# A cross-check of the expert loop's F32R token transpose against a plain fp32 transpose

A Trainium2 kernel in raw Bass, reviewed for correctness before it was run.

## The reference

~~~python
import numpy as np
import jax
import jax.numpy as jnp
def _softmax(x, axis=-1):
    return jax.nn.softmax(x, axis=axis)
def _gelu(x):
    return jax.nn.gelu(x, approximate=True)
def _silu(x):
    return jax.nn.silu(x)
def _sigmoid(x):
    return jax.nn.sigmoid(x)
def _layernorm(x, axis=-1, eps=1e-05):
    m = jnp.mean(x, axis=axis, keepdims=True)
    v = jnp.var(x, axis=axis, keepdims=True)
    return (x - m) / jnp.sqrt(v + eps)
def _scatter_add(tgt, idx, src, axis=0):
    return tgt.at[idx].add(src)
def _segment_sum(src, seg, n):
    return jax.ops.segment_sum(src, seg, n)
kernel_name = 'mk_xattn_ffn_d1_seqx_r4_265f0b'
def setup_inputs(seed: int=0):
    np.random.seed(seed)
    _w = jnp.asarray
    def _rec_inputs():
        import jax
        import jax.numpy as jnp
        _rk = jax.random.key(seed)
        x = 7.22e-05 + 1 * jax.random.normal(jax.random.fold_in(_rk, 1), (8, 112, 512), jnp.float32)
        _lenS = 112 - jax.random.randint(jax.random.fold_in(_rk, 7), (8,), 0, max(1, 112 // 4) + 1, jnp.int32)
        _lenS2 = 375 - jax.random.randint(jax.random.fold_in(_rk, 8), (8,), 0, max(1, 375 // 4) + 1, jnp.int32)
        _ctx_512P = jax.random.normal(jax.random.fold_in(_rk, 11), (8, 16, 128), jnp.float32)
        _ctx_512c = jax.random.dirichlet(jax.random.fold_in(_rk, 511), 0.3 * jnp.ones((16,), jnp.float32), (8, 375))
        _ctx_512t = jnp.einsum('bsk,bkd->bsd', _ctx_512c, _ctx_512P)
        _ctx_512t = _ctx_512t * jax.lax.rsqrt(jnp.mean(jnp.square(_ctx_512t)) + 1e-12) * 0.953939
        ctx_512 = -0.000514642 + 1.00011 * (_ctx_512t + 0.3 * jax.random.normal(jax.random.fold_in(_rk, 611), (8, 375, 128), jnp.float32))
        return (x, ctx_512)
    x, ctx_512 = _rec_inputs()
    def _L0_xattn_setup():
        import jax, jax.numpy as jnp
        import numpy as np
        B, S, H, NH, L = (2, 512, 512, 16, 128)
        HD = H // NH
        key = jax.random.key(seed)
        k1, k2, k3, k4, k5 = jax.random.split(key, 5)
        scale = 0.02
        return {'q': jax.random.normal(k1, (B, S, H), dtype=jnp.float32), 'latent_kv': jax.random.normal(k2, (B, S, L), dtype=jnp.float32), 'Wq': jax.random.normal(k3, (H, H), dtype=jnp.float32) * scale, 'Wkv_expand': jax.random.normal(k4, (2 * H, L), dtype=jnp.float32) * scale, 'Wout': jax.random.normal(k5, (H, H), dtype=jnp.float32) * scale}
    _L0_xattn_all = _L0_xattn_setup()
    _L0_xattn_in = {k: v for k, v in _L0_xattn_all.items() if k in ('Wq', 'Wkv_expand', 'Wout')}
    del _L0_xattn_all
    def _L0_ffn_setup():
        import jax, jax.numpy as jnp
        import numpy as np
        TOP_K = 2
        key = jax.random.key(seed)
        ks = jax.random.split(key, 6)
        B, S, H, F, E = (1, 512, 512, 352, 8)
        Fs = 2 * F
        std = jnp.float32(0.02)
        return {'hidden_states': jax.random.normal(ks[0], (B, S, H), jnp.float32), 'gate_weight': jax.random.normal(ks[1], (E, H), jnp.float32) * std, 'gate_up_weights': jax.random.normal(ks[2], (E, 2 * F, H), jnp.float32) * std, 'down_weights': jax.random.normal(ks[3], (E, H, F), jnp.float32) * std, 'shared_gate_up': jax.random.normal(ks[4], (2 * Fs, H), jnp.float32) * std, 'shared_down': jax.random.normal(ks[5], (H, Fs), jnp.float32) * std}
    _L0_ffn_all = _L0_ffn_setup()
    _L0_ffn_in = {k: v for k, v in _L0_ffn_all.items() if k in ('gate_weight', 'gate_up_weights', 'down_weights', 'shared_gate_up', 'shared_down')}
    del _L0_ffn_all
    return {'x': x, 'ctx_512': ctx_512, 'L0_xattn_Wq': _L0_xattn_in['Wq'], 'L0_xattn_Wkv_expand': _L0_xattn_in['Wkv_expand'], 'L0_xattn_Wout': _L0_xattn_in['Wout'], 'L0_ffn_gate_weight': _L0_ffn_in['gate_weight'], 'L0_ffn_gate_up_weights': _L0_ffn_in['gate_up_weights'], 'L0_ffn_down_weights': _L0_ffn_in['down_weights'], 'L0_ffn_shared_gate_up': _L0_ffn_in['shared_gate_up'], 'L0_ffn_shared_down': _L0_ffn_in['shared_down']}
def reference(x, ctx_512, L0_xattn_Wq, L0_xattn_Wkv_expand, L0_xattn_Wout, L0_ffn_gate_weight, L0_ffn_gate_up_weights, L0_ffn_down_weights, L0_ffn_shared_gate_up, L0_ffn_shared_down):
    import jax
    import jax.numpy as jnp
    def _L0_xattn_ref(q, latent_kv, Wq, Wkv_expand, Wout):
        import jax, jax.numpy as jnp
        import numpy as np
        B, S, H, NH, L = (2, 512, 512, 16, 128)
        HD = H // NH
        b, sq, _ = q.shape
        sk = latent_kv.shape[1]
        qp = q @ Wq.T
        kv = latent_kv @ Wkv_expand.T
        k, v = jnp.split(kv, 2, axis=-1)
        qh = qp.reshape(b, sq, NH, HD).transpose(0, 2, 1, 3)
        kh = k.reshape(b, sk, NH, HD).transpose(0, 2, 1, 3)
        vh = v.reshape(b, sk, NH, HD).transpose(0, 2, 1, 3)
        inv_sqrt_d = 1.0 / jnp.sqrt(jnp.float32(HD))
        scores = jnp.einsum('bhqd,bhkd->bhqk', qh, kh) * inv_sqrt_d
        causal = jnp.tril(jnp.ones((sq, sk), dtype=bool))
        scores = jnp.where(causal, scores, jnp.finfo(scores.dtype).min)
        attn = jax.nn.softmax(scores, axis=-1)
        out = jnp.einsum('bhqk,bhkd->bhqd', attn, vh)
        out = out.transpose(0, 2, 1, 3).reshape(b, sq, H)
        return out @ Wout.T
    def _L0_ffn_ref(hidden_states, gate_weight, gate_up_weights, down_weights, shared_gate_up, shared_down):
        import jax, jax.numpy as jnp
        import numpy as np
        TOP_K = 2
        B, S, H = hidden_states.shape
        E, twoF, _ = gate_up_weights.shape
        F = twoF // 2
        T = B * S
        x = hidden_states.reshape(T, H)
        logits = x @ gate_weight.T
        scores = jax.nn.softmax(logits, axis=-1)
        topk_w, topk_idx = jax.lax.top_k(scores, TOP_K)
        combine = jnp.zeros((T, E), x.dtype).at[jnp.arange(T)[:, None], topk_idx].add(topk_w)
        gu = jnp.einsum('th,efh->tef', x, gate_up_weights)
        act = jax.nn.silu(gu[..., :F]) * gu[..., F:]
        y = jnp.einsum('tef,te,ehf->th', act, combine, down_weights)
        Fs = shared_gate_up.shape[0] // 2
        sgu = x @ shared_gate_up.T
        sact = jax.nn.silu(sgu[:, :Fs]) * sgu[:, Fs:]
        y = y + sact @ shared_down.T
        return y.reshape(B, S, H)
    x = x + _L0_xattn_ref(_layernorm(x, axis=-1), ctx_512, L0_xattn_Wq, L0_xattn_Wkv_expand, L0_xattn_Wout)
    x = x + _L0_ffn_ref(_layernorm(x, axis=-1), L0_ffn_gate_weight, L0_ffn_gate_up_weights, L0_ffn_down_weights, L0_ffn_shared_gate_up, L0_ffn_shared_down)
    return x
_drawn_inputs = setup_inputs
def setup_inputs(seed=0):
    import zlib
    import numpy as np
    out = dict(_drawn_inputs(seed))
    spreads = {}
    factors = {'L0_xattn_Wq': 8.0,
     'L0_ffn_gate_weight': 5.505,
     'L0_ffn_gate_up_weights': 4.622,
     'L0_ffn_down_weights': 4.645,
     'L0_ffn_shared_gate_up': 3.661,
     'L0_ffn_shared_down': 3.662}
    for name, (base, spread) in spreads.items():
        noise = np.random.default_rng([zlib.crc32(name.encode()), seed]).standard_normal(out[name].shape)
        drawn = base * np.exp(spread * noise) if base else spread * noise
        out[name] = jnp.asarray(drawn.astype(out[name].dtype))
    for name, factor in factors.items():
        out[name] = (out[name] * factor).astype(out[name].dtype)
    return out
~~~

## The kernel before

This version passed the check below.

Parts that the change does not touch are left out, as marked.

~~~python
import numpy as np
import concourse.bass as bass
from concourse import mybir
from concourse.alu_op_type import AluOpType as ALU
ACT = mybir.ActivationFunctionType
F32 = mybir.dt.float32
U32 = mybir.dt.uint32
I32 = mybir.dt.int32
F32R = mybir.dt.float32r
AX = mybir.AxisListType
P = 128
LN_EPS = 1e-5
MASKED = -3.0e38
class SbufMap:
    def __init__(self, nc):
        self.nc = nc
        self.at = -(-nc.sbuf_base // 32) * 32
    def region(self, nbytes):
        start, self.at = self.at, self.at + -(-nbytes // 32) * 32
        assert self.at <= self.nc.sbuf_usable_end, self.at
        return start
    def tensor(self, name, shape, dtype=F32):
# ... lines 23 to 29 left out
def build(nc, x, ctxT, wqT, wkvT, woT, gateT, guT, dnT, sguT, sdnT, out):
    NB, SQ, H = x.shape
    L = ctxT.shape[0]
    C = H // P
    HD = 32
    NH = H // HD
    R = P // HD
    E = guT.shape[0]
    F = dnT.shape[1]
    FS = sdnT.shape[0]
    T = NB * SQ
    TOPK = 2
    NT = (TOPK * T + E * (P - 1)) // P
    BLK = 4
    NBLK = NB // BLK
    W = BLK * SQ
    NX = T // P
    XB = (BLK, NX - BLK)
    X0 = (0, BLK)
    XC = tuple(slice(X0[t] * P, (X0[t] + XB[t]) * P) for t in range(NBLK))
    WX = tuple(n * P for n in XB)
    RING = 2 * P
    assert NX * P == T and NX == 7
    FK = [(k, min(P, F - k)) for k in range(0, F, P)]
    FSK = [(k, min(P, FS - k)) for k in range(0, FS, P)]
    NJ = len(FSK)
    ND = NJ - 1
    assert all(w == P for _, w in FSK[:ND]) and FSK[ND][1] == P // 2
    SCALE = float(np.float32(1.0) / np.sqrt(np.float32(HD)))
    assert L == P and NT == 21 and NB == 8 and R == 4
    m = SbufMap(nc)
    GU, DN = C * 2 * F, len(FK) * H
# ... lines 62 to 90 left out
    SD_BUF = (0, 1, 2, 0, 2, 1)
# ... lines 92 to 102 left out
    for k, cursor in enumerate((att, [x2T_at, x2T_at + 4 * C * T])):
        xnT.append(tuple(m.inside(cursor, f"xnT{k}_{part}", [P, C, WX[k]], F32R) for part in ("hi", "lo")))
    qT = m.inside(att, "qT", [P, C, T])
    kT = [m.inside(att, f"kT{i}", [P, C, W]) for i in range(NBLK)]
    v_sb = m.inside(att, "v_sb", [SQ, H])
    score_at = [sg_end + 4 * 2 * H, shared_end - 4 * 2 * H]
    RP = 2
# ... lines 110 to 113 left out
    probT = [m.inside(att, f"probT{r}", [SQ, C, SQ]) for r in range(R)]
    oT = (nc.alloc_sbuf_tensor_at("oT_hi", [P, C, RING], F32R, offset=act0_at),
          m.inside(score_at, "oT_lo", [P, C, RING], F32R))
    x2T = (nc.alloc_sbuf_tensor_at("x2T_hi", [P, C, T], F32R, offset=x2T_at),
           nc.alloc_sbuf_tensor_at("x2T_lo", [P, C, T], F32R, offset=wq_at))
    keep = [att[0], wq_at]
    keep_from = keep[0]
    XW = H + 8
    x2n = m.inside(keep, "x2n", [P, NX, XW])
    token = x2n[:, :, H:H + 1].bitcast(I32)
    weight = x2n[:, :, H + 1]
    dn_end = [w_exp_at + 4 * (E * GU + (e + 1) * DN) for e in range(E)]
    n_early = sum(end <= keep_from for end in dn_end)
    n_late = sum(end > wq_at for end in dn_end)
    loop = [x2T_at, x2T_at + 4 * C * T]
    pair = lambda cursor, name, shape: tuple(m.inside(cursor, f"{name}_{part}", shape, F32R) for part in ("hi", "lo"))
    xsT = pair(loop, "xsT", [P, C, P])
    silu_e = m.inside(loop, "silu_e", [P, F])
    act_e = m.inside(loop, "act_e", [P, F])
    actT_split = pair(loop, "actT_split", [P, P])
    actT_plain = m.inside(loop, "actT_plain", [P, len(FK) - 1, P])
    y_sb = [m.inside(loop, f"y_sb{i}", [P, H]) for i in range(2)]
    parts = [shared_at, shared_end]
    gu_parts = m.inside(parts, "gu_parts", [P, C, 2, 2 * F], F32R)
    gu2 = tuple(gu_parts[:, :, part, :] for part in range(2))
    assert parts[0] <= act_at
    dn2 = pair(parts, "dn", [P, H])
    sb = lambda name, shape, dtype=F32: m.inside(small, name, shape, dtype)
    xs_in = sb("xs_in", [P, XW])
    no_row = nc.alloc_sbuf_tensor_at("no_row", [P, XW], F32, offset=act_p_at)
    ident_f = sb("ident_f", [P, P], F32R)
    negmax = sb("negmax", [SQ, R, C])
    rowsum = sb("rowsum", [SQ, R, C])
    rrow = sb("rrow", [SQ, R, C])
    bn1, mv1, var1, rstd1 = (m.inside(score_at, n, [P, NX, k]) for n, k in (("bn1", 6), ("mv1", 2), ("var1", 1), ("rstd1", 1)))
    bn2, mv2, var2, rstd2 = (sb(n, [P, NX, k]) for n, k in (("bn2", 6), ("mv2", 2), ("var2", 1), ("rstd2", 1)))
    minus_half = sb("minus_half", [P, 1])
    sb = lambda name, shape, dtype=F32: m.inside(keep, name, shape, dtype)
    tri = sb("tri", [P, P])
    ones = sb("ones", [P, P])
    down8 = sb("down8", [P, NX, E])
    below = sb("below", [P, E, E])
    thresh = sb("thresh", [P, E, T // P])
    tile_no = sb("tile_no", [1, NT, E])
    rt = lambda name: sb(name, [P, NX, E])
    logit, pexp, prb, eq, cand, oh1, oh2, prb2 = (rt(n) for n in "logit pexp prb eq cand oh1 oh2 prb2".split())
    rv = lambda name: sb(name, [P, NX])
    lmax, lsum, lrec, first1, first2 = (rv(n) for n in "lmax lsum lrec first1 first2".split())
    picked = sb("picked", [P, NX + 1, E])
    before = sb("before", [P, NX + 1, E])
    count = sb("count", [P, E])
    overs = sb("over", [P, E, T // P])
    tiles = sb("tiles", [P, E])
    tilesb = sb("tilesb", [P, E, E])
    base = sb("base", [P, E])
    rank = rt("rank")
    slot = rt("slot")
    slot1 = rt("slot1")
    slot2 = rt("slot2")
    slot_i = m.inside(small, "slot_i", [P, TOPK, NX], U32)
    started = sb("started", [1, NT, E])
    eid_f = sb("eid_f", [1, NT])
    eid = m.inside(small, "eid", [1, NT], I32)
    second_w = m.inside(small, "second_w", [P, NX])
    dest = m.inside(small, "dest", [P, NT, 2], U32)
    bank = [nc.alloc_psum_tensor(f"bank{i}", [P, 512], F32) for i in range(8)]
    S = bank[0:4]
    A, B, CC, D = bank[4:8]
    xs_dram = nc.dram_tensor("xs_dram", [NT * P, XW], F32, kind="Internal")
    def ring_parts(b):
        at = b * SQ % RING
        first = min(SQ, RING - at)
        parts = [(slice(at, at + first), slice(0, first))]
        if first < SQ:
            parts.append((slice(0, SQ - first), slice(first, SQ)))
        return parts
    names = (
        "x0 x0b xrest wq wkv wo wgate ctx0 ctx1 wsg0 wsg1 wsd0 wsd1 wsd2 we we_late "
        "const zt sel zero idf "
        "ctx_hi ctx_lo wkv_hi wkv_lo wkv_lo2 wq_hi wq_lo wq_lo2 wo_hi wo_lo wg_hi wg_lo wsg_hi wsg_lo wsd_hi wsd_lo "
        "bs1 st1 rs1a rs1b xn T1 xnT_hi xnT_lo Q QT K KT V Vs "
        "pmask S ms mask exp rr prob prob3 PT probT O oT_hi oT_lo "
        "op x1 bs2 st2 rs2a rs2b x2n T2 x2T_hi x2T_lo "
        "lgT lgs lg rt rtc lexp trip rank rk pos scat1 w2 scat2 tok ysum0 dest "
        "sg ssil sact sact_hi sact_lo sdn sres "
        "xin Tx xs_hi xs_lo gu_hi gu_lo dn_hi dn_lo eg esil eact Ta aT_hi aT_lo aT edn_split edn ey yst").split()
    s = {n: nc.alloc_semaphore(f"s_{n}") for n in names}
    with nc.Block() as block:
        @block.sync
        def _(sp):
            tiles_of = lambda dram, n0, n1: dram[n0 * P:n1 * P, :].rearrange("(n p) d -> p n d", p=P)
            x_rows = x.rearrange("b q d -> (b q) d")
            def load_ctx(k):
                at = slice(k * BLK, (k + 1) * BLK)
                sp.dma_start(ctx[:, at, :], ctxT[:, at, 0:SQ]).then_inc(s[f"ctx{k}"], 16)
            load_ctx(0)
            sp.dma_start(xres[:, 0, :], x_rows[0:P, :]).then_inc(s["x0"], 16)
            sp.dma_start(w_kv[:, :], wkvT).then_inc(s["wkv"], 16)
            sp.dma_start(xres[:, 1:BLK, :], tiles_of(x_rows, 1, BLK)).then_inc(s["x0b"], 16)
            sp.dma_start(w_q[:, :, :], wqT.rearrange("(c p) d -> p c d", p=P)).then_inc(s["wq"], 16)
            sp.dma_start(xres[:, BLK:NX, :], tiles_of(x_rows, BLK, NX)).then_inc(s["xrest"], 16)
            load_ctx(1)
            def load_sg(j):
                k, w = FSK[j]
                for n in range(2):
                    sp.dma_start(w_sg[j % 2][:, :, n * w:(n + 1) * w], sguT[:, :, n * FS + k:n * FS + k + w])\
# ... lines 220 to 229 left out
            load_sd(1)
            sp.wait_ge(s["zt"], 2)
            sp.dma_start(xs_dram[:, :].rearrange("(n p) d -> p n d", p=P),
                         no_row[:, :].unsqueeze(1).to_broadcast([P, NT, XW])).then_inc(s["zero"], 16)
            sp.dma_start(out[T:T + P, :], no_row[:, 0:H]).then_inc(s["ysum0"], 16)
            def load_gu(e, sem):
# ... lines 236 to 250 left out
            def load_x(i):
                sp.dma_start(xs_in[:, 0:H], xs_dram[bass.ds(i * P, P), 0:H]).then_inc(s["xin"], 16)
            for e in range(0, 2):
                load_gu(e, s["we"])
# ... lines 255 to 275 left out
            sp.dma_start(dest[:, :, :], xs_dram[:, H:H + 2].bitcast(U32).rearrange("(n p) o -> p n o", p=P),
                         allow_slow_non_contiguous=True).then_inc(s["dest"], 16)
            sp.wait_ge(s["sg"], NBLK * NJ)
            for e in range(E - n_late, E):
                load_dn(e, s["we_late"])
            sp.wait_ge(s["Tx"], 1)
            load_x(1)
            def start_sum(n0, n1):
                sp.dma_start(tiles_of(out, n0, n1), xres[:, n0:n1, :]).then_inc(s["ysum0"], 16)
            sp.wait_ge(s["sres"], NX * ND - XB[1] + 1)
            start_sum(0, BLK + 1)
            sp.wait_ge(s["Tx"], 2)
            load_x(2)
            sp.wait_ge(s["sres"], NX * ND)
            start_sum(BLK + 1, NX)
            with sp.Fori(3, NT) as i:
                sp.wait_ge(s["Tx"], i)
                load_x(i)
            sp.wait_ge(s["yst"], 16 * NT)
            sp.wait_ge(s["ysum0"], 16 * 3)
        @block.gpsimd
        def _(pool):
            cnt = [0]
            def own(ins):
                cnt[0] += 1
                ins.then_inc(s["sel"], 1)
                pool.wait_ge(s["sel"], cnt[0])
            own(pool.memset(ident[:, :], 0.0))
            pool.affine_select(out=ident[:, :], in_=ident[:, :], compare_op=ALU.not_equal, fill=1.0, base=0,
                               pattern=[[-1, P]], channel_multiplier=1).then_inc(s["const"], 1)
            pool.memset(minus_half[:, :], -0.5).then_inc(s["const"], 1)
            pool.memset(no_row[:, :], 0.0).then_inc(s["zt"], 1)
            pool.wait_ge(s["zt"], 1)
            pool.iota(no_row[:, H:H + 1].bitcast(I32), [[0, 1]], base=T, channel_multiplier=1).then_inc(s["zt"], 1)
            own(pool.memset(mask[:, :, :], 0.0))
            pool.affine_select(out=mask[:, :, :], in_=mask[:, :, :], compare_op=ALU.is_ge, fill=MASKED, base=0,
                               pattern=[[0, C], [-1, SQ]], channel_multiplier=1).then_inc(s["const"], 1)
            pool.wait_ge(s["const"], 3)
            def normalised(b, r):
                pool.wait_ge(s["rr"], R * b + r + 1)
# ... lines 316 to 318 left out
            def rstd(n, stats, var, rs, mv, own_sem, done):
                pool.wait_ge(s[stats], n + 1)
                pool.tensor_scalar(var[:, n, :], mv[:, n, 1:2], LN_EPS, 1.0, ALU.add, ALU.mult).then_inc(s[own_sem], 1)
                pool.wait_ge(s[own_sem], n + 1)
                pool.tensor_tensor(rs[:, n, :], var[:, n, :], minus_half[:, :], ALU.pow).then_inc(s[done], 1)
# ... lines 324 to 351 left out
            own(pool.iota(tile_no[:, :, :], [[1, NT], [0, E]], base=0, channel_multiplier=0,
                          allow_small_or_imprecise_dtypes=True))
            pool.memset(before[:, 0:1, :], 0.0).then_inc(s["const"], 1)
            own(pool.memset(x2n[:, :, H:XW], 0.0))
            pool.iota(token, [[P, NX], [0, 1]], base=0, channel_multiplier=1).then_inc(s["tok"], 1)
            def apply2(n):
                pool.wait_ge(s["rs2b"], n + 1)
                pool.tensor_scalar(x2n[:, n, 0:H], xres[:, n, :], mv2[:, n, 0:1], rstd2[:, n, :],
                                   ALU.subtract, ALU.mult).then_inc(s["x2n"], 1)
            for n in range(NB):
                if n >= 3:
# ... lines 363 to 366 left out
            for n in (NX - 2, NX - 1):
                rstd(n, "st2", var2, rstd2, mv2, "rs2a", "rs2b")
            pool.wait_ge(s["zero"], 16)
            pool.wait_ge(s["x2n"], NX)
            pool.wait_ge(s["pos"], 2)
# ... lines 372 to 384 left out
            for i in range(NT):
# ... lines 386 to 388 left out
                pool.indirect_dma_start(
                    out=out[:, :], out_offset=bass.IndirectOffsetOnAxis(ap=dest[:, i, 0:1], axis=0),
                    in_=y_sb[i % 2][:, :], in_offset=None, compute_op=ALU.add).then_inc(s["yst"], 16)
        @block.tensor
        def _(pe):
            def transposes(dst, src):
                for c in range(C):
                    ins = pe.transpose(dst[:, c * P:(c + 1) * P], src[:, c * P:(c + 1) * P], ident[:, :])
                return ins
            def product(dst, terms, start=True, stop=True, first=0, last=None):
                passes = [(a[i], b[j]) for a, b in terms for i, j in ((1, 0), (0, 1), (0, 0))]
                for n, (a, b) in list(enumerate(passes))[first:last]:
# ... lines 401 to 458 left out
            def keep_busy(banks, times):
                with pe.Fori(0, times):
                    for b in banks:
                        pe.transpose(b[:, 0:P], ident[:, :], ident[:, :])
            pe.wait_ge(s["const"], 1)
            keep_busy((A, B, CC, D), 6)
            t1(0, S[0])
# ... lines 466 to 490 left out
            def fill(j):
# ... lines 492 to 494 left out
                if j >= 2:
                    pe.wait_ge(s["oT_hi"], 1)
                    pe.wait_ge(s["oT_lo"], 1)
                k_proj(1, j, CC)
            for b in range(NB):
                if b + 1 < NB:
# ... lines 501 to 509 left out
                for r in range(R):
# ... lines 511 to 520 left out
                    if r == 1 and b >= 3:
                        t2(b - 3, CC)
                    if r == 3 and b >= 2:
                        out_proj(b - 2, 7, 9)
# ... lines 525 to 528 left out
                    if r == 0:
                        pe.wait_ge(s["Vs"], b + 1)
                    if r >= 2:
                        pe.wait_ge(s["probT"], R * b + r - 1)
                    for c in range(C):
                        ins = pe.transpose((A, B)[r % 2][0:SQ, c * SQ:(c + 1) * SQ], prob[r][:, c, :],
                                           ident[0:SQ, 0:SQ])
                    ins.then_inc(s["PT"], 1)
                if b >= 2:
                    out_proj(b - 2, 9, 3 * C)
                pe.wait_ge(s["KT"], C + 2 if b == 0 else C * NBLK)
                if b >= 3:
                    pe.wait_ge(s["x2T_hi"], b - 2)
                    pe.wait_ge(s["x2T_lo"], b - 2)
                for h in range(NH):
                    r, c = h % R, h // R
                    if c == 0:
                        pe.wait_ge(s["probT"], R * b + r + 1)
                    ins = pe.matmul(CC[HD * r:HD * (r + 1), c * SQ:(c + 1) * SQ], v_sb[:, h * HD:(h + 1) * HD],
                                    probT[r][:, c, :], start=True, stop=True)
                ins.then_inc(s["O"], 1)
                if b + 1 < NB:
                    v_proj(b + 1)
            shared_gu(0, 0, (1,))
            t2(NX - 2, B)
            pe.wait_ge(s["x1"], NX - 1)
            out_proj(NX - 1, 0, 3 * C)
            def t_x(i):
                pe.wait_ge(s["xin"], 16 * i + 16)
                pe.wait_ge(s["idf"], 1)
                for c in range(C):
                    ins = pe.transpose(S[2][:, c * P:(c + 1) * P].bitcast(F32R),
                                       xs_in[:, c * P:(c + 1) * P].bitcast(F32R), ident_f[:, :])
                ins.then_inc(s["Tx"], 1)
            out_bank = (B, CC, D, A)
            def shared_down(j, t, tiles=slice(None)):
                pe.wait_ge(s["wsd_hi"], j + 1)
                pe.wait_ge(s["wsd_lo"], j + 1)
                pe.wait_ge(s["sact_hi"], NBLK * j + t + 1)
                pe.wait_ge(s["sact_lo"], NBLK * j + t + 1)
                for i in range(XB[t])[tiles]:
                    if t > 0:
                        pe.wait_ge(s["sres"], NX * j + i + 1)
                    elif j > 0:
                        pe.wait_ge(s["sres"], NX * (j - 1) + i + 1 + (BLK if i < XB[1] else 0))
                    if i == BLK - 1 and j == 0:
                        pe.wait_ge(s["rt"], 1)
                    if i == BLK - 1 and j == 1:
                        pe.wait_ge(s["rk"], 2)
                    n = X0[t] + i
                    ins = product(out_bank[i][:, :], [(both(act_s2[t], every, slice(i * P, (i + 1) * P)),
                                                       both(w_sd2[SD_BUF[j]], every, every))], stop=j < ND - 1)
                    if j == ND - 1:
                        cols = slice(n * P, (n + 1) * P)
                        pe.wait_ge(s["wsd_hi"], NJ)
                        pe.wait_ge(s["wsd_lo"], NJ)
                        pe.wait_ge(s["sact_hi"], NBLK * ND + t + 1)
                        pe.wait_ge(s["sact_lo"], NBLK * ND + t + 1)
                        pe.matmul(out_bank[i][:, :], act_p[:, cols], w_sd2[SD_BUF[ND]][1][:, :], start=False, stop=False)
                        ins = pe.matmul(out_bank[i][:, :], act_p[:, cols], w_sd2[SD_BUF[ND]][0][:, :], start=False, stop=True)
                    ins.then_inc(s["sdn"], 1)
            def logits(t):
                product((CC, D)[t][0:E, 0:WX[t]], [(both(w_gate2, every, c, every), both(x2T, every, c, XC[t]))
                                                   for c in range(C)]).then_inc(s["lgT"], 1)
            pe.wait_ge(s["oT_lo"], NB)
# ... lines 594 to 607 left out
            for n in range(NX):
                ins = pe.transpose(A[:, n * E:(n + 1) * E], lgT[:, n * P:(n + 1) * P], ident[0:E, 0:E])
            ins.then_inc(s["lg"], 1)
            shared_down(0, 0)
# ... lines 612 to 615 left out
            pe.wait_ge(s["sres"], BLK)
            pe.matmul(A[:, 0:NX * E], tri[:, :], picked[:, 0:NX, :], start=True, stop=False)
            pe.matmul(A[:, 0:NX * E], ones[:, :], before[:, 0:NX, :], start=False, stop=True).then_inc(s["rank"], 1)
            pe.matmul(A[:, NX * E:(NX + 1) * E], ones[:, :], before[:, NX, :], start=True, stop=True)\
                .then_inc(s["rank"], 1)
            shared_down(1, 0)
# ... lines 622 to 634 left out
            def gate_up(i, chunks=range(C)):
                pe.wait_ge(s["xs_hi"], i + 1)
                pe.wait_ge(s["xs_lo"], i + 1)
                for c in chunks:
                    pe.wait_ge(s["gu_hi"], C * i + c + 1)
                    pe.wait_ge(s["gu_lo"], C * i + c + 1)
                    for n, (x_, w_) in enumerate(((0, 1), (0, 0), (1, 0))):
                        for dst, f0 in ((S[0], 0), (S[1], F)):
                            ins = pe.matmul(dst[:, 0:F], xsT[x_][:, c, :], gu2[w_][:, c, f0:f0 + F],
                                            start=c == 0 and n == 0, stop=c == C - 1 and n == 2)
                    ins.then_inc(s["eg"], 1)
            def expert(i):
                return pe.value_load(eid[0:1, bass.ds(i, 1)], min_val=0, max_val=E - 1)
            def down(i, e):
                pe.wait_ge(s["aT_hi"], i + 1)
                pe.wait_ge(s["aT_lo"], i + 1)
                pe.wait_ge(s["dn_hi"], i + 1)
                pe.wait_ge(s["dn_lo"], i + 1)
                product(A[:, :], [(both(actT_split, every, every), both(dn2, every, every))], stop=False).then_inc(s["edn_split"], 1)
                pe.wait_ge(s["aT"], i + 1)
                for k, (_, w) in list(enumerate(FK))[1:]:
                    ins = pe.matmul(A[:, :], actT_plain[0:w, k - 1, :], w_dn[0:w, bass.ds(e * DN + k * H, H)],
                                    start=False, stop=k == len(FK) - 1)
                ins.then_inc(s["edn"], 1)
            def last_down(i, e):
                for half, bank_ in enumerate((A, D)):
# ... lines 661 to 663 left out
                    for k, (_, w) in list(enumerate(FK))[1:]:
                        pe.matmul(bank_[:, 0:H // 2], actT_plain[0:w, k - 1, :], w_dn[0:w, bass.ds(e * DN + (k * H + at), H // 2)],
                                  start=k == 1, stop=False)
                    for what in ("aT_hi", "aT_lo", "dn_hi", "dn_lo"):
                        pe.wait_ge(s[what], i + 1)
                    product(bank_[:, 0:H // 2], [(both(actT_split, every, every), both(dn2, every, cols))], start=False)\
                        .then_inc(s["edn"], 1)
            def fill_with_transposes(bank_, times):
                for _ in range(times):
                    pe.transpose(bank_[:, 0:P], ident[:, :], ident[:, :])
            def t_act(i):
                pe.wait_ge(s["eact"], i + 1)
                for k, (f0, w) in enumerate(FK):
                    ins = pe.transpose((S[3] if k == 0 else B)[0:w, k * P:(k + 1) * P], act_e[:, f0:f0 + w], ident[:, :])
                ins.then_inc(s["Ta"], 1)
            gate_up(0)
            t_x(1)
            shared_down(ND - 1, 1, slice(XB[1] - 1, None))
            pe.wait_ge(s["sres"], NX * ND - XB[1] + 1)
            t_act(0)
            gate_up(1)
            t_x(2)
            pe.wait_ge(s["pos"], 3)
            pe.wait_ge(s["we"], 16 * (3 * E - 2 * n_late))
            pe.wait_ge(s["we_late"], 16 * 2 * n_late)
            down(0, expert(0))
            t_act(1)
            with pe.Fori(2, NT - 1) as i:
                e = expert(i - 1)
                gate_up(i)
                t_x(i + 1)
                pe.wait_ge(s["ey"], i - 1)
                down(i - 1, e)
                t_act(i)
            e_last = [expert(i) for i in (NT - 2, NT - 1)]
            gate_up(NT - 1, range(1))
            pe.wait_ge(s["ey"], NT - 2)
            down(NT - 2, e_last[0])
            gate_up(NT - 1, range(1, C))
            pe.wait_ge(s["sres"], NX * ND)
            fill_with_transposes(CC, 8)
            t_act(NT - 1)
            fill_with_transposes(CC, 5)
            pe.wait_ge(s["ey"], NT - 1)
            last_down(NT - 1, e_last[1])
        @block.scalar
        def _(act):
            def copy_out(dst, src, sem):
                act.activation(dst, src, ACT.Copy).then_inc(s[sem], 1)
            def as_chunks(b, w=SQ, p=P):
                return b[0:p, 0:C * w].rearrange("p (c q) -> p c q", c=C)
            def hi(dst, src, sem):
                copy_out(dst, src, sem)
            def put_xnT(n, bank_):
                act.wait_ge(s["T1"], n + 1)
                at = n % BLK * P
                hi(xnT[n // BLK][0][:, :, at:at + P], as_chunks(bank_, P), "xnT_hi")
            def put_qT(k, j, bank_):
                act.wait_ge(s["Q"], C * k + j + 1)
# ... lines 723 to 729 left out
            def put_x2T(n, bank_):
                act.wait_ge(s["T2"], n + 1)
                hi(x2T[0][:, :, n * P:(n + 1) * P], as_chunks(bank_, P), "x2T_hi")
            def sg_hi(j):
                act.wait_ge(s[f"wsg{j % 2}"], 32 * (j // 2 + 1))
# ... lines 735 to 748 left out
            def put_pT(b, r):
                act.wait_ge(s["PT"], R * b + r + 1)
                copy_out(probT[r][:, :, :], as_chunks((A, B)[r % 2], p=SQ), "probT")
            def put_oT(b):
                parts = ring_parts(b)
# ... lines 754 to 849 left out
            for j in range(2, NJ):
# ... lines 851 to 856 left out
                if j + 1 < NJ:
                    sd_hi(j + 1)
            def xs_hi(i):
                act.wait_ge(s["Tx"], i + 1)
                hi(xsT[0][:, :, :], as_chunks(S[2], w=P), "xs_hi")
            def expert(i):
                return act.value_load(eid[0:1, i:i + 1], min_val=0, max_val=E - 1)
            def gu_hi(e, i, c, first=False):
                if not first:
                    act.wait_ge(s["eg"], C * (i - 1) + c + 1)
# ... lines 867 to 935 left out
        def _(dve):
# ... lines 937 to 940 left out
            def apply(n, dst, mv, rs, ready, done):
                dve.wait_ge(s[ready], n + 1)
                dve.tensor_scalar(dst, xres[:, n, :], mv[:, n, 0:1], rs[:, n, :],
                                  ALU.subtract, ALU.mult).then_inc(s[done], 1)
            def lo(parts, src, hi_sem, value, sem, at):
                dve.wait_ge(s[hi_sem], value)
                hi_, lo_ = (t[at] for t in parts)
                dve.tensor_tensor(lo_, src, hi_.bitcast(F32), ALU.subtract).then_inc(s[sem], 1)
            def as_chunks(b, w=SQ):
                return b[:, 0:C * w].rearrange("p (c q) -> p c q", c=C)
            def stats1(n):
# ... lines 952 to 959 left out
            def add_attention(n):
                dve.wait_ge(s["op"], n + 1)
                dve.tensor_tensor(xres[:, n, :], xres[:, n, :], D[:, :], ALU.add).then_inc(s["x1"], 1)
                dve.wait_ge(s["x1"], n + 1)
                stats(n, bn2, mv2, "bs2", "st2")
# ... lines 965 to 974 left out
            def masked(b, r):
                dve.wait_ge(s["S"], R * b + r + 1)
                scores = S[r][0:SQ, 0:C * SQ].rearrange("p (c k) -> p c k", c=C)
                if r >= RP:
                    dve.tensor_tensor(score[r][:, :, :], scores, mask[:, :, :], ALU.add).then_inc(s["ms"], 1)
                    dve.wait_ge(s["ms"], (R - RP) * b + r - RP + 1)
                    scores = score[r][:, :, :]
                dve.tensor_reduce(negmax[:, r, :], scores, AX.X, ALU.max, negate=True).then_inc(s["mask"], 1)
            def normalised(b, r):
                dve.wait_ge(s["exp"], R * b + r + 1)
# ... lines 985 to 992 left out
            def put_qT(j):
                dve.wait_ge(s["Q"], C + j + 1)
                dve.tensor_scalar(qT[:, j, XC[1]], D[:, 0:WX[1]], SCALE, None, ALU.mult).then_inc(s["QT"], 1)
            def put_kT(j):
                dve.wait_ge(s["K"], C + j + 1)
                dve.tensor_copy(kT[1][:, j, :], CC[:, 0:W]).then_inc(s["KT"], 1)
            def put_v(n):
                dve.wait_ge(s["V"], n + 1)
# ... lines 1001 to 1029 left out
            for n in range(2, BLK):
                xnT_lo(n, S[n])
            dve.wait_ge(s["const"], 3)
            dve.tensor_copy(ident_r[:, :], ident[0:SQ, 0:SQ]).then_inc(s["pmask"], 1)
            dve.tensor_copy(mask_r[:, :, :], mask[:, :, :]).then_inc(s["pmask"], 1)
            dve.tensor_copy(ident_f[:, :], ident[:, :]).then_inc(s["idf"], 1)
            ctx_lo(1)
            dve.wait_ge(s["xrest"], 16)
# ... lines 1038 to 1090 left out
            def shared_act(j, t):
# ... lines 1092 to 1097 left out
                to = act_s[t] if j < ND else silu_s[t]
                dve.tensor_tensor(to[0:w, :], up, silu_s[t][0:w, :], ALU.mult).then_inc(s["sact"], 1)
                if j < ND:
                    lo(act_s2[t], act_s[t][:, :], "sact_hi", n + 1, "sact_lo", (whole, whole))
# ... lines 1102 to 1128 left out
            dve.wait_ge(s["lg"], 1)
            dve.wait_ge(s["const"], 4)
            dve.wait_ge(s["tok"], 1)
            lg = A[:, 0:NX * E].rearrange("p (n e) -> p n e", e=E)
            link(dve.tensor_reduce(lmax[:, :], lg, AX.X, ALU.max))
            dve.tensor_tensor(logit[:, :, :], lg, over_e(lmax[:, :]), ALU.subtract).then_inc(s["rt"], 1)
            dve.wait_ge(s["lexp"], 1)
            link(dve.tensor_reduce(lsum[:, :], pexp[:, :, :], AX.X, ALU.add))
            link(dve.reciprocal(lrec[:, :], lsum[:, :]))
            link(dve.tensor_tensor(prb[:, :, :], pexp[:, :, :], over_e(lrec[:, :]), ALU.mult))
            pick(prb, weight, first1, oh1)
            link(dve.scalar_tensor_tensor(out=prb2[:, :, :], in0=oh1[:, :, :], scalar=-2.0, in1=prb[:, :, :],
                                          op0=ALU.mult, op1=ALU.add))
            pick(prb2, second_w[:, :], first2, oh2)
            link(dve.tensor_tensor(picked[:, 0:NX, :], oh1[:, :, :], oh2[:, :, :], ALU.add))
            for n in range(NX):
                last = dve.tensor_tensor(before[:, n + 1, :], before[:, n, :], picked[:, n, :], ALU.add)
                if n < NX - 1:
                    link(last)
# ... lines 1148 to 1158 left out
            link(dve.tensor_tensor(overs[:, :, :], count[:, :].unsqueeze(2).to_broadcast([P, E, T // P]),
                                   thresh[:, :, :], ALU.is_gt))
            link(dve.tensor_reduce(tiles[:, :], overs[:, :, :], AX.X, ALU.add))
            link(dve.tensor_tensor(tilesb[:, :, :], tiles[:, :].unsqueeze(1).to_broadcast([P, E, E]),
                                   below[:, :, :], ALU.mult))
            link(dve.tensor_reduce(base[:, :], tilesb[:, :, :], AX.X, ALU.add))
            link(dve.scalar_tensor_tensor(out=slot[:, :, :], in0=base[:, :].unsqueeze(1).to_broadcast([P, NX, E]),
                                          scalar=float(P), in1=rank[:, :, :],
                                          op0=ALU.mult, op1=ALU.add))
            link(dve.tensor_tensor(slot1[:, :, :], slot[:, :, :], oh1[:, :, :], ALU.mult))
            link(dve.tensor_tensor(slot2[:, :, :], slot[:, :, :], oh2[:, :, :], ALU.mult))
            with nc.allow_low_precision(reason="slots are whole numbers under 2^24, exact in both types"):
                dve.tensor_reduce(slot_i[:, 0, :], slot1[:, :, :], AX.X, ALU.add).then_inc(s["pos"], 1)
                dve.tensor_reduce(slot_i[:, 1, :], slot2[:, :, :], AX.X, ALU.add).then_inc(s["pos"], 1)
            link(dve.tensor_tensor(started[:, :, :], tile_no[:, :, :], base[0:1, :].unsqueeze(1).to_broadcast([1, NT, E]),
                                   ALU.is_ge))
            link(dve.tensor_reduce(eid_f[:, :], started[:, :, :], AX.X, ALU.add))
            dve.tensor_scalar(eid[:, :], eid_f[:, :], -1.0, None, ALU.add).then_inc(s["pos"], 1)
            for j in range(2, ND):
                for t in range(NBLK):
                    add_shared(j - 1, t)
                    shared_act(j, t)
                if j + 2 < NJ:
                    sg_lo(j + 2)
                if j + 1 < NJ:
                    sd_lo(j + 1)
            shared_act(ND, 0)
            shared_act(ND, 1)
            def xs_lo(i):
                lo(xsT, as_chunks(S[2], P), "xs_hi", i + 1, "xs_lo", (whole, whole, whole))
            def expert(i):
                return dve.value_load(eid[0:1, i:i + 1], min_val=0, max_val=E - 1)
            def gu_lo(e, i, c):
                lo(gu2, w_gu[:, bass.ds(e * GU + c * 2 * F, 2 * F)], "gu_hi", C * i + c + 1, "gu_lo", (whole, c, whole))
            def dn_lo(e, i):
                lo(dn2, w_dn[:, bass.ds(e * DN, H)], "dn_hi", i + 1, "dn_lo", (whole, whole))
            def expert_act(i):
                dve.wait_ge(s["esil"], i + 1)
                dve.tensor_tensor(act_e[:, :], S[1][:, 0:F], silu_e[:, :], ALU.mult).then_inc(s["eact"], 1)
            def aT_lo(i):
                lo(actT_split, S[3][:, 0:P], "aT_hi", i + 1, "aT_lo", (whole, whole))
            e = expert(0)
            for c in range(C - 1):
                gu_lo(e, 0, c)
                add_shared(ND - 1, 0, c, c + 1)
            add_shared(ND - 1, 0, C - 1)
            xs_lo(0)
            gu_lo(e, 0, C - 1)
            add_shared(ND - 1, 1, 0, 1)
            for i in range(NT):
                if i + 1 < NT:
                    e_next = expert(i + 1)
                    for c in range(2):
                        gu_lo(e_next, i + 1, c)
                if i == NT - 1:
                    dn_lo(e, i)
                expert_act(i)
                if i + 1 < NT:
                    xs_lo(i + 1)
                    for c in range(2, C):
                        gu_lo(e_next, i + 1, c)
# ... lines 1220 to 1224 left out
def kernel(x, ctx_512, L0_xattn_Wq, L0_xattn_Wkv_expand, L0_xattn_Wout, L0_ffn_gate_weight,
# ... lines 1226 to 1228 left out
    def by_rows(w):
        t = np.swapaxes(np.asarray(w), -1, -2)
        t = t.reshape(*t.shape[:-2], t.shape[-2] // P, P, t.shape[-1])
        return np.swapaxes(t, -3, -2)
    arrays = {
        "x": x,
# ... lines 1235 to 1246 left out
    args = [nc.dram_tensor(n, a.shape, F32, kind="ExternalInput").ap() for n, a in arrays.items()]
    tokens, width = x.shape[0] * x.shape[1], x.shape[2]
    out = nc.dram_tensor("out", [tokens + P, width], F32, kind="ExternalOutput").ap()
# ... lines 1250 to 1253 left out
~~~

## The change

The expert loop transposes each gathered token tile in F32R, reading the fp32 bits of `xs_in` through a bitcast. The change also transposes the same tile in plain fp32 into the bank `CC`. VectorE subtracts the two results, scales the difference by 1e8 and adds it back before the low half of `xsT` is formed. If the two transposes agree bit for bit, the output is unchanged; any lost bit becomes a gross error.

~~~diff
--- before.py
+++ after.py
@@ -140,8 +140,9 @@
     dn2 = pair(parts, "dn", [P, H])
     sb = lambda name, shape, dtype=F32: m.inside(small, name, shape, dtype)
     xs_in = sb("xs_in", [P, XW])
     no_row = nc.alloc_sbuf_tensor_at("no_row", [P, XW], F32, offset=act_p_at)
+    diff = [nc.alloc_sbuf_tensor_at(f"diff{i}", [P, H], F32, offset=act0_at + 2048 * i) for i in range(2)]
     ident_f = sb("ident_f", [P, P], F32R)
     negmax = sb("negmax", [SQ, R, C])
     rowsum = sb("rowsum", [SQ, R, C])
     rrow = sb("rrow", [SQ, R, C])
@@ -188,9 +189,9 @@
             parts.append((slice(0, SQ - first), slice(first, SQ)))
         return parts
     names = (
         "x0 x0b xrest wq wkv wo wgate ctx0 ctx1 wsg0 wsg1 wsd0 wsd1 wsd2 we we_late "
-        "const zt sel zero idf "
+        "const zt sel zero idf chk Tc "
         "ctx_hi ctx_lo wkv_hi wkv_lo wkv_lo2 wq_hi wq_lo wq_lo2 wo_hi wo_lo wg_hi wg_lo wsg_hi wsg_lo wsd_hi wsd_lo "
         "bs1 st1 rs1a rs1b xn T1 xnT_hi xnT_lo Q QT K KT V Vs "
         "pmask S ms mask exp rr prob prob3 PT probT O oT_hi oT_lo "
         "op x1 bs2 st2 rs2a rs2b x2n T2 x2T_hi x2T_lo "
@@ -552,15 +553,21 @@
             shared_gu(0, 0, (1,))
             t2(NX - 2, B)
             pe.wait_ge(s["x1"], NX - 1)
             out_proj(NX - 1, 0, 3 * C)
-            def t_x(i):
+            def t_x(i, plain=False):
                 pe.wait_ge(s["xin"], 16 * i + 16)
+                if plain:
+                    t_x_plain()
                 pe.wait_ge(s["idf"], 1)
                 for c in range(C):
                     ins = pe.transpose(S[2][:, c * P:(c + 1) * P].bitcast(F32R),
                                        xs_in[:, c * P:(c + 1) * P].bitcast(F32R), ident_f[:, :])
                 ins.then_inc(s["Tx"], 1)
+            def t_x_plain():
+                for c in range(C):
+                    ins = pe.transpose(CC[:, c * P:(c + 1) * P], xs_in[:, c * P:(c + 1) * P], ident[:, :])
+                ins.then_inc(s["Tc"], 1)
             out_bank = (B, CC, D, A)
             def shared_down(j, t, tiles=slice(None)):
                 pe.wait_ge(s["wsd_hi"], j + 1)
                 pe.wait_ge(s["wsd_lo"], j + 1)
@@ -690,9 +697,9 @@
             t_act(1)
             with pe.Fori(2, NT - 1) as i:
                 e = expert(i - 1)
                 gate_up(i)
-                t_x(i + 1)
+                t_x(i + 1, True)
                 pe.wait_ge(s["ey"], i - 1)
                 down(i - 1, e)
                 t_act(i)
             e_last = [expert(i) for i in (NT - 2, NT - 1)]
@@ -1184,8 +1191,21 @@
                     sd_lo(j + 1)
             shared_act(ND, 0)
             shared_act(ND, 1)
             def xs_lo(i):
+                if i >= 3:
+                    n = 3 * (i - 3)
+                    dve.wait_ge(s["Tx"], i + 1)
+                    dve.wait_ge(s["Tc"], i - 2)
+                    dve.tensor_copy(diff[0][:, :], CC[:, :]).then_inc(s["chk"], 1)
+                    dve.wait_ge(s["chk"], n + 1)
+                    dve.tensor_tensor(diff[0][:, :], S[2][:, :], diff[0][:, :], ALU.subtract).then_inc(s["chk"], 1)
+                    dve.wait_ge(s["chk"], n + 2)
+                    dve.scalar_tensor_tensor(out=diff[1][:, :], in0=diff[0][:, :], scalar=1.0e8, in1=S[2][:, :],
+                                             op0=ALU.mult, op1=ALU.add).then_inc(s["chk"], 1)
+                    dve.wait_ge(s["chk"], n + 3)
+                    lo(xsT, as_chunks(diff[1], P), "xs_hi", i + 1, "xs_lo", (whole, whole, whole))
+                    return
                 lo(xsT, as_chunks(S[2], P), "xs_hi", i + 1, "xs_lo", (whole, whole, whole))
             def expert(i):
                 return dve.value_load(eid[0:1, i:i + 1], min_val=0, max_val=E - 1)
             def gu_lo(e, i, c):
~~~

## The check

The check is the build for the chip, then a run in the instruction-level simulator with its race detector on. The run must end, and the outputs must be finite and agree with the reference within bounds. The ways it can end:

A. it passes
B. a data race: two accesses to the same memory (SBUF, PSUM or DRAM) that nothing orders, a PSUM bank conflict among them
C. a semaphore race: a wait that different increments can meet, or an increment or clear that is not ordered with a wait and can change what the wait sees
D. deadlock or hang: instructions wait on each other for ever, whether the build finds the cycle, the simulator stops, or the run times out
E. NaN or inf turns up in an output or on the way
F. wrong values: finite, but they differ from the reference by more than the check allows
G. a read of memory that was never written or still holds another tile's data, or an access out of bounds
H. the build refuses the kernel: no space, an operand or instruction that the hardware rules do not allow, or a check of the builder such as low-precision accumulation
I. the chip stops the program with an error

## The review, before the run

**Trip counts.** With NT = 21, `pe.Fori(2, NT - 1)` runs i = 2..19, so `t_x(i + 1, True)` covers tiles 3..20. That gives 18 increments of `Tc`. `xs_lo` takes the new path for `i >= 3`, also 18 tiles, and waits `Tc >= i - 2`, which is 1..18. `chk` rises by three per tile, and `n = 3 * (i - 3)` matches every wait. Each new semaphore has one producing engine. The name list reaches 118 semaphores, under the 256 on the core, of which some are reserved.

**Deadlock.** `Tc` is raised just before `Tx` in PE order, and `xs_hi` already depended on `Tx`. No new cycle appears.

**Bank CC, first write.** This looks dangerous. Before `t_act(0)` PE waits only for `sres >= 33`, and the shared result of t=1, i=1 still sits in CC for VectorE. SP, however, waits `sres >= NX * ND` (35) before `start_sum(BLK + 1, NX)`, and issues `load_x(3)` only after that. `t_x(3, True)` first waits `xin >= 64`. The CC read is therefore ordered before the plain transpose.

**CC, later trips and tail.** `gate_up(i)` waits `xs_lo >= i + 1`, and `xs_lo` is raised after the CC copy of tile i. `t_x_plain` for tile i+1 follows it. `fill_with_transposes(CC, 8)` comes after `gate_up(NT - 1, ...)`, which waits for the last `xs_lo`. The other loop banks are S[0], S[1], S[2], S[3], A and B; D joins at the end.

**xs_in.** The plain transposes precede the F32R ones on PE, and `Tx` rides on the last F32R one. SP's reload after `Tx` is safe.

**diff buffers.** They occupy 4096 bytes at `act0_at`, exactly the range of `oT_hi`. `oT_hi` is live beside the `score_at` tiles, so this range must lie clear of those in use. `gu_parts` cannot reach the activations because of `assert parts[0] <= act_at`. `dn2` is placed after that assert, and the layout lines are hidden, so an overlap with `dn2` is unlikely but not excluded. The earlier users (attention, shared activations of block 0) end before `add_shared(ND - 1, 0, ...)`, long before `xs_lo(3)`.

**Same-engine hazards.** Copy, subtract and scale-add are chained through `chk`. The next trip's write of `diff[1]` follows the old `lo` read through `xs_lo`, PE and `Tx`.

**Operands.** Each VectorE instruction has at most one PSUM input, all start at partition 0, and all are full [128, 512] fp32. CC is fully written by four 128-column transposes. Nothing is read unwritten.

**Numerics.** The scheme fails loudly if the F32R transpose rounds. The Trainium skill, "PSUM — Partial Sum Buffer", says transposes write the input dtype uncast, so the difference should be exactly 0 and 1e8·0 + S[2] = S[2]. The padding rows are zeros, so no inf or NaN arises. The unchanged hi/lo scheme also relies on S[2] holding full fp32.

**Least trusted place.** The VectorE subtract and scale-add read S[2] after waiting only on `Tx`, `Tc` and `chk`. ScalarE's `xs_hi` reads S[2] after the same `Tx`. The old code read S[2] on VectorE only after `xs_hi`; now that wait comes inside `lo`, after two reads. The same skill page counts read against read in one bank as a collision. The kernel also splits `t_act` over S[3] and B, as if to avoid this.

No byte is written in the pair, so it is not an ordinary race. In time the CC copy takes about (120+512)/0.96 = 658 ns, against about (172+512)/1.2 = 570 ns for ScalarE's read. The reads should miss each other, but only timing says so. If the detector demands order between reads of one bank, this is where it stops.

Chances: A 46%, B 35%, C 1%, D 2%, E 1%, F 12%, G 1%, H 1%, I 1%.

Forecast: A

## The result

The version failed with a data race.

~~~text
PsumBankConflict: PSUM bank conflict (core 0): DVE READ(bank2) and the earlier Activation READ(bank2) both use PSUM bank 2, partitions 0-31, and nothing orders them: the earlier instruction is Activation instruction #274 and engine DVE is only synchronized with Activation instructions through #273. Two engines may not access one 2048-byte PSUM bank within the same 32-partition quadrant at the same time, reads included and whether or not their bytes overlap (here partitions 0-127 on Activation and 0-127 on DVE): the bank is one single-ported RAM per partition and the hardware does not arbitrate. On trn2 the NEFF runs to completion and NRT reports TRAINIUM_NC_ERROR_TYPE_PSUM_COLLISION (NRT_EXEC_COMPLETED_WITH_ERR, code 1004), a colliding read can return corrupted data and a colliding Activation or DVE write is mostly dropped; measured for every pairing of a PE write, an Activation read or write and a DVE read or write in one block, clean across quadrants and across banks. Order the two with a semaphore wait, or put them on different banks. (neuron-cc's scheduler fences such pairs, in a pass concourse does not run; Tile serializes the accesses to each PSUM bank.)
Prior Instruction I-3088 : ACT Activation wait:S[s_Tx]>=4 out=[dt.float32r@xsT_hi_121_set:[[512, 128], [1, 512]]] in=[dt.float32@bank2_set:[[512, 128], [1, 512]], 0, 1, 0] func=ActivationFunctionType.Copy  update:S[s_xs_hi]++1
Current Instruction I-4932 : DVE TensorTensor wait:S[s_chk]>=1 out=[dt.float32@diff0_135_set:[[512, 128], [1, 512]]] in=[dt.float32@bank2_set:[[512, 128], [1, 512]], dt.float32@diff0_135_set:[[512, 128], [1, 512]]] op=AluOpType.subtract  update:S[s_chk]++1
~~~

## The repair

A later version passed the same check. Against the failing version:

~~~diff
--- before.py
+++ after.py
@@ -1188,19 +1188,19 @@
                 if j + 2 < NJ:
                     sg_lo(j + 2)
                 if j + 1 < NJ:
                     sd_lo(j + 1)
             shared_act(ND, 0)
             shared_act(ND, 1)
             def xs_lo(i):
                 if i >= 3:
                     n = 3 * (i - 3)
-                    dve.wait_ge(s["Tx"], i + 1)
+                    dve.wait_ge(s["xs_hi"], i + 1)
                     dve.wait_ge(s["Tc"], i - 2)
                     dve.tensor_copy(diff[0][:, :], CC[:, :]).then_inc(s["chk"], 1)
                     dve.wait_ge(s["chk"], n + 1)
                     dve.tensor_tensor(diff[0][:, :], S[2][:, :], diff[0][:, :], ALU.subtract).then_inc(s["chk"], 1)
                     dve.wait_ge(s["chk"], n + 2)
                     dve.scalar_tensor_tensor(out=diff[1][:, :], in0=diff[0][:, :], scalar=1.0e8, in1=S[2][:, :],
                                              op0=ALU.mult, op1=ALU.add).then_inc(s["chk"], 1)
                     dve.wait_ge(s["chk"], n + 3)
                     lo(xsT, as_chunks(diff[1], P), "xs_hi", i + 1, "xs_lo", (whole, whole, whole))
~~~

## Why

The fault lies in what the new branch of `xs_lo` waits for before it reads S[2]. S[2] is `bank[2]`, the "bank 2" of the message.

For tile i, PE writes S[2] in `t_x` and raises `Tx`. ScalarE's `xs_hi` does `act.wait_ge(s["Tx"], i + 1)` and then copies S[2] into `xsT[0]`, raising `xs_hi` when it completes. In the old `xs_lo`, VectorE's only S[2] read sat inside `lo`, behind `dve.wait_ge(s[hi_sem], value)` with `hi_sem` equal to `"xs_hi"`. So VectorE read the bank only after ScalarE had finished reading it.

The new branch starts with `dve.wait_ge(s["Tx"], i + 1)`. That is the same event that releases ScalarE. VectorE then copies CC, and its next two instructions, the subtract and the `scalar_tensor_tensor`, both read S[2]. The `xs_hi` wait comes only afterwards, inside the final `lo`. `Tc` comes from PE and `chk` from VectorE itself, so neither says anything about ScalarE's read.

The message fits the first tile on this path. The ScalarE instruction waits `s_Tx>=4`, so i + 1 = 4 and i = 3. The VectorE subtract waits `s_chk>=1`, so n + 1 = 1, n = 0, and again i = 3. The ScalarE copy is instruction #274, and VectorE is known to be behind ScalarE only through #273. Both operands span partitions 0-127, and the tool reports quadrant 0-31. It objects although both are reads, because two engines may not use one bank and quadrant together.

The subtract is the first S[2] read in the branch, so the run stops there. The `scalar_tensor_tensor` after it is just as exposed, since nothing about ScalarE is waited for in between.

The repair is one line: `dve.wait_ge(s["xs_hi"], i + 1)` replaces the `Tx` wait. `xs_hi` rises on completion of ScalarE's S[2] read, so all later VectorE reads of S[2] follow it. Dropping the `Tx` wait loses nothing, because that ScalarE copy itself waited for `Tx >= i + 1`, so the PE write is still ordered before VectorE. This is a cure and does not merely hide the report: it adds the missing edge. The `xs_hi` wait inside the later `lo` is then already met.

The rest of the change has no part in the fault. The `Tc` wait and the plain transposes into CC, the `diff` buffers at `act0_at`, the `chk` chain and the 1e8 scaling all stand unchanged in the version that passed. That pass also shows that the two transposes agree closely enough, in the simulator, for the output to stay within bounds.

Moving the wait to just after the CC copy should also order the two S[2] reads and let the copy overlap ScalarE (not run). The evidence does not show whether the two reads overlapped in simulated time; the report rests on missing order.

## On a chip

It can do harm on a chip: the Trainium skill's page "PSUM — Partial Sum Buffer" reports that ScalarE and VectorE reads overlapping in one bank and quadrant raised `PSUM_COLLISION` on every execute measured, with status 1004 and mostly wrong data read. By the code, a corrupted S[2] in the subtract would be multiplied by 1e8 and carried into `xsT`. Whether the two reads overlap in this kernel on silicon is shown by nothing here.

## The review in hindsight

The review found the exact place and mechanism under "Least trusted place": VectorE reads S[2] after only `Tx`, `Tc` and `chk`, while ScalarE reads it after the same `Tx`, and the old order came from `xs_hi`. It even recalled that reads against reads count as a collision. It then forecast A at 46% against B at 35%.

The step that went wrong is letting the estimate behind "The reads should miss each other" outweigh the rest of that sentence, "but only timing says so", which was right. The 658 ns against 570 ns comparison assumes that ScalarE starts its copy the moment `Tx` rises. ScalarE has its own instruction stream, and `Tx` only permits the start. If ScalarE starts its copy later, its read can slide into VectorE's subtract. No semaphore in the printed branch bounds that.

The remark "it is not an ordinary race" is true of two reads, but it does not speak against B. The check's own wording of B includes "a PSUM bank conflict", and no written byte is needed for one. Once the review had stated that nothing but timing separates the two reads, the missing `xs_hi` wait before `S[2][:, :]` was enough to choose B.

## What to carry to other kernels

When a change adds a reader of a PSUM bank, list every other engine that touches that bank and quadrant, readers included, and name the semaphore that orders each pair. Two engines released by the same producer's semaphore are not ordered with each other by that semaphore. When new code is put in front of an existing helper, look at the wait inside that helper: reads placed before it lose its protection. A duration estimate does not replace a wait; an order checker asks for the wait.
